# Building the scaled and unscaled transposed unit vectors for the attention scores: work split between Vector and Scalar engines, and the waits around it

A Trainium2 kernel in raw Bass, reviewed for correctness before it was run.

## The reference

~~~python
import numpy as np
import jax
import jax.numpy as jnp
def _softmax(x, axis=-1):
    return jax.nn.softmax(x, axis=axis)
def _gelu(x):
    return jax.nn.gelu(x, approximate=True)
def _silu(x):
    return jax.nn.silu(x)
def _sigmoid(x):
    return jax.nn.sigmoid(x)
def _layernorm(x, axis=-1, eps=1e-05):
    m = jnp.mean(x, axis=axis, keepdims=True)
    v = jnp.var(x, axis=axis, keepdims=True)
    return (x - m) / jnp.sqrt(v + eps)
def _scatter_add(tgt, idx, src, axis=0):
    return tgt.at[idx].add(src)
def _segment_sum(src, seg, n):
    return jax.ops.segment_sum(src, seg, n)
kernel_name = 'mk_gnn_resnorm_d2_gnn_r32_673f43'
def setup_inputs(seed: int=0):
    np.random.seed(seed)
    _w = jnp.asarray
    def _rec_inputs():
        import jax
        import jax.numpy as jnp
        _gk = jax.random.key(seed)
        x = 0.5001 + 0.2887 * jax.random.normal(jax.random.fold_in(_gk, 1), (3125, 128), jnp.float32)
        _s = jax.random.randint(jax.random.fold_in(_gk, 2), (50000,), 0, 3125, jnp.int32)
        _d = jax.random.randint(jax.random.fold_in(_gk, 3), (50000,), 0, 3125, jnp.int32)
        _loop = jnp.arange(3125, dtype=jnp.int32)
        src = jnp.concatenate([_s, _d, _loop])
        dst = jnp.concatenate([_d, _s, _loop])
        _o = jnp.argsort(dst, stable=True)
        src = src[_o]
        dst = dst[_o]
        edge_type_9 = jax.random.randint(jax.random.fold_in(_gk, 12), (103125,), 0, 9, jnp.int32)
        return (x, src, dst, edge_type_9)
    x, src, dst, edge_type_9 = _rec_inputs()
    def _L0_gnn_setup():
        import jax, jax.numpy as jnp
        import numpy as np
        N_NODES = 50000
        HIDDEN = 128
        N_REL = 9
        N_LAYERS = 3
        N_EDGES = 18750
        key = jax.random.key(seed)
        k1, k2, k3, k4, k5 = jax.random.split(key, 5)
        edge_index = jax.random.randint(k1, (2, N_EDGES), 0, N_NODES, dtype=jnp.int64 if jax.config.jax_enable_x64 else jnp.int32)
        edge_type = jax.random.randint(k2, (N_EDGES,), 0, N_REL, dtype=edge_index.dtype)
        embeddings = jax.random.uniform(k3, (N_NODES, HIDDEN), dtype=jnp.float32)
        weights = jax.random.uniform(k4, (N_LAYERS, N_REL, HIDDEN, HIDDEN), dtype=jnp.float32)
        biases = jax.random.uniform(k5, (N_LAYERS, N_REL, HIDDEN), dtype=jnp.float32)
        return {'edge_index': edge_index, 'edge_type': edge_type, 'embeddings': embeddings, 'weights': weights, 'biases': biases}
    _L0_gnn_all = _L0_gnn_setup()
    _L0_gnn_in = {k: v for k, v in _L0_gnn_all.items() if k in ('weights', 'biases')}
    del _L0_gnn_all
    def _L1_gnn_setup():
        import jax, jax.numpy as jnp
        import numpy as np
        N_NODES = 1250
        N_EDGES = 20000
        D_FEAT = 128
        key = jax.random.key(seed)
        k1, k2, k3, k4 = jax.random.split(key, 4)
        x = jax.random.normal(k1, (N_NODES, D_FEAT), dtype=jnp.float32)
        beta = jax.random.uniform(k2, (1,), dtype=jnp.float32)
        row = jax.random.randint(k3, (N_EDGES,), 0, N_NODES)
        col = (row + 1 + jax.random.randint(k4, (N_EDGES,), 0, N_NODES - 1)) % N_NODES
        edge_index = jnp.stack([row, col]).astype(jnp.int64)
        return {'x': x, 'beta': beta, 'edge_index': edge_index}
    _L1_gnn_all = _L1_gnn_setup()
    _L1_gnn_in = {k: v for k, v in _L1_gnn_all.items() if k in ('beta',)}
    del _L1_gnn_all
    return {'x': x, 'src': src, 'dst': dst, 'edge_type_9': edge_type_9, 'L0_gnn_weights': _L0_gnn_in['weights'], 'L0_gnn_biases': _L0_gnn_in['biases'], 'L1_gnn_beta': _L1_gnn_in['beta']}
def reference(x, src, dst, edge_type_9, L0_gnn_weights, L0_gnn_biases, L1_gnn_beta):
    import jax
    import jax.numpy as jnp
    def _L0_gnn_ref(edge_index, edge_type, embeddings, weights, biases):
        import jax, jax.numpy as jnp
        import numpy as np
        N_NODES = 50000
        HIDDEN = 128
        N_REL = 9
        N_LAYERS = 3
        N_EDGES = 18750
        L = weights.shape[0]
        N = embeddings.shape[0]
        dest = edge_index[0]
        src = edge_index[1]
        out = embeddings
        for l in range(L):
            X = jnp.einsum('ne,ref->rnf', out, weights[l])
            msg = X[edge_type, src] + biases[l][edge_type]
            hidden = jax.ops.segment_sum(msg, dest, num_segments=N)
            if l + 1 < L:
                hidden = jax.nn.relu(hidden)
            out = hidden
        return out
    def _L1_gnn_ref(x, beta, edge_index):
        import jax, jax.numpy as jnp
        import numpy as np
        N_NODES = 1250
        N_EDGES = 20000
        D_FEAT = 128
        num_nodes = x.shape[0]
        row, col = (edge_index[0], edge_index[1])
        loop = jnp.arange(num_nodes, dtype=row.dtype)
        row = jnp.concatenate([row, loop])
        col = jnp.concatenate([col, loop])
        norm = jnp.linalg.norm(x, axis=1)
        alpha = jnp.sum(x[row] * x[col], axis=1) / (norm[row] * norm[col])
        alpha = alpha * beta[0]
        amax = jax.ops.segment_max(alpha, row, num_segments=num_nodes)
        alpha = jnp.exp(alpha - amax[row])
        denom = jax.ops.segment_sum(alpha, row, num_segments=num_nodes)
        alpha = alpha / denom[row]
        out = jax.ops.segment_sum(alpha[:, None] * x[col], row, num_segments=num_nodes)
        return out
    edge_index = jnp.stack([src, dst])
    x = _layernorm(x + _L0_gnn_ref(edge_index, edge_type_9, x, L0_gnn_weights, L0_gnn_biases), axis=-1)
    x = _layernorm(x + _L1_gnn_ref(x, L1_gnn_beta, edge_index), axis=-1)
    return x
_drawn_inputs = setup_inputs
def setup_inputs(seed=0):
    import zlib
    import numpy as np
    out = dict(_drawn_inputs(seed))
    spreads = {}
    factors = {}
    for name, (base, spread) in spreads.items():
        noise = np.random.default_rng([zlib.crc32(name.encode()), seed]).standard_normal(out[name].shape)
        drawn = base * np.exp(spread * noise) if base else spread * noise
        out[name] = jnp.asarray(drawn.astype(out[name].dtype))
    for name, factor in factors.items():
        out[name] = (out[name] * factor).astype(out[name].dtype)
    return out
~~~

## The kernel before

This version failed with a data race:

~~~text
PsumBankConflict: PSUM bank conflict (core 0): Activation READ(ps) and the earlier DVE READ(ps) both use PSUM bank 0, partitions 0-31, and nothing orders them: the earlier instruction is DVE instruction #9093 and engine Activation is only synchronized with DVE instructions through #9090. Two engines may not access one 2048-byte PSUM bank within the same 32-partition quadrant at the same time, reads included and whether or not their bytes overlap (here partitions 0-127 on DVE and 0-127 on Activation): the bank is one single-ported RAM per partition and the hardware does not arbitrate. On trn2 the NEFF runs to completion and NRT reports TRAINIUM_NC_ERROR_TYPE_PSUM_COLLISION (NRT_EXEC_COMPLETED_WITH_ERR, code 1004), a colliding read can return corrupted data and a colliding Activation or DVE write is mostly dropped; measured for every pairing of a PE write, an Activation read or write and a DVE read or write in one block, clean across quadrants and across banks. Order the two with a semaphore wait, or put them on different banks. (neuron-cc's scheduler fences such pairs, in a pass concourse does not run; Tile serializes the accesses to each PSUM bank.)
[cut]
~~~

Parts that the change does not touch are left out, as marked.

~~~python
from contextlib import ExitStack
import concourse.bass as bass
from concourse import mybir
F32 = mybir.dt.float32
BF16 = mybir.dt.bfloat16
F16 = mybir.dt.float16
I32 = mybir.dt.int32
I16 = mybir.dt.int16
ALU = mybir.AluOpType
ACT = mybir.ActivationFunctionType
AX = mybir.AxisListType
P = 128
U = 8
HALF = 4
RB = 102
GR = 28
BODY = 56
SLOTS = 4
BIG = 1.0e30
EPS = 1e-05
X0 = 6
KR = 4
ROW_BIT = 15
DIGIT = 11
def gnn_program(nc, x, src, dst, edge_type, weights, biases, beta, out):
    N, D = x.shape
    E = src.shape[0]
    L, R = weights.shape[0], weights.shape[1]
    NB = -(-N // P)
    NP = NB * P
    LAST = N - (NB - 1) * P
    RF = R * D
    ET = -(-E // (P * U)) * U
    FULL = E // ET
    REST = E - FULL * ET
    assert D == P and FULL == P - 1
    MB = -(-N // RB)
    NK = MB + 1
    PAD_ROW = MB * RB
    NT = -(-((E + MB * (P - 1)) // P) // BODY) * BODY
    TURNS = NT // BODY
    KW = NT + GR
    HALVES = GR // 2
    PUTS = {-(-HALVES * n // SLOTS) - 1: n + 1 for n in range(1, BODY // HALVES + 1)}
    CP = 304
    EP = ET - CP
    HW = NT // 2
    ROW_SHIFT = 19
    ROW_MUL = -(-(1 << ROW_SHIFT) // RB)
    BLOCK_SHIFT = 10
    BLOCK_MUL = -(-(1 << BLOCK_SHIFT) // NB)
    JB = 5
    JOINT_MUL = -(-(1 << BLOCK_SHIFT) // JB)
# ... lines 54 to 60 left out
    XC = RF // G3
    XU = 5
    XB = 3
    XQ = NB * XC
    assert NB % XU == 0 and RF % G3 == 0
    XN = NB // XU
    BANKS = -(-NP // 512)
    assert BANKS == 7
    WIDTH = [min(512, NP - 512 * c) for c in range(BANKS)]
    CG = NB // JB
    CW = JB * RB
    assert CG <= 8 - XB and CW <= 512 and SLOTS * RB <= 512
    CB = 20
    CTURNS = -(-NT // CB)
    CQ = CTURNS * CB
    assert (L - 1) * TURNS < CTURNS < L * TURNS and CB % 2 == 0 and CQ < KW
    PARTS = [[] for _ in range(BODY)]
    for n in range(CG * CB):
        PARTS[n * BODY // (CG * CB)].append((n // CG, n % CG))
    SC = 448
    SN = -(-N // SC)
    SW = SN * SC
    SK = NB * SN
    assert SN == BANKS
    table = nc.dram_tensor("scattered_edges", (P * NT, 1), I32, kind="Internal").ap()
    xt = nc.dram_tensor("x_of_type", (R * NP, D), F32, kind="Internal").ap()
    counts = nc.dram_tensor("edge_counts", (NB, P, NP), F32, kind="Internal").ap()
    absent = nc.dram_tensor("edge_absent", (NB, P, NP), BF16, kind="Internal").ap()
    with ExitStack() as ctx:
        def sb(name, shape, dt=F32):
            return ctx.enter_context(nc.sbuf_tensor(name, shape, dt))
        def sem(name):
            return ctx.enter_context(nc.semaphore(name))
        nodes = sb("nodes", [P, NB, D])
        wsb = sb("wsb", [P, L * R, D])
        bias = sb("bias", [P, L * RF])
        hB = sb("hB", [P, NP])
        ident = sb("ident", [P, P])
        negi = sb("negi", [P, P], BF16)
# ... lines 100 to 109 left out
        ends = sb("ends", [P, MB], I32)
        betab = sb("betab", [P, 1])
        big = sb("big", [P, 1])
        idx = sb("idx", [P, GR], I32)
# ... lines 114 to 120 left out
        REGION = 26900
# ... lines 122 to 144 left out
        grow = part(GR * D).rearrange("p (u d) -> p u d", u=GR)
        hA = part(NP)
        xst = part(XU * RF).rearrange("p (u w) -> p u w", u=XU)
        cl = part(CG * P, BF16).rearrange("p (u w) -> p u w", u=2)
# ... lines 149 to 168 left out
        ps = ctx.enter_context(nc.psum_tensor("ps", [P, 8, 512], F32))
# ... lines 170 to 173 left out
        s_a = sem("s_a")
        s_t = sem("s_t")
        s_fill = sem("s_fill")
        s_scat = sem("s_scat")
# ... lines 178 to 203 left out
        s_bt = sem("s_bt")
        s_ut = sem("s_ut")
        s_mk = [sem(f"s_mk{u}") for u in range(3)]
        s_pa = sem("s_pa")
# ... lines 208 to 231 left out
        def _(dve):
# ... lines 233 to 256 left out
            step(nc_.tensor_copy(keyb, posi))
            step(nc_.tensor_scalar(posi, posi, float(MB - 1), -float(RB), ALU.min, ALU.mult))
            step(nc_.tensor_tensor(posi, srci, posi, ALU.add))
            step(nc_.scalar_tensor_tensor(out=word, in0=typei, scalar=float(NP), in1=dsti,
# ... lines 261 to 274 left out
            step(nc_.tensor_tensor(cnt, last, prev, ALU.subtract), "counts")
            dve.wait_ge(s_t, 2)
            step(nc_.tensor_copy(pre, ps[:, 0, 0:NK]))
            step(nc_.tensor_copy(tot, ps[:, 1, 0:NK]), "totals")
# ... lines 279 to 334 left out
            with dve.Fori(0, EP // U) as i:
                for u in range(U):
# ... lines 337 to 345 left out
                    if k == 1:
                        reg_wait(dve, s_cell, i * U + u)
                        take_few(1 - h, i * U + (h + 1) * KR)
            dve.wait_ge(s_t, 3)
            for n in range(2):
                nc_.tensor_scalar(blkt[:, n * HW:(n + 1) * HW], ps[:, 5 + n, 0:HW], float(RB), None, ALU.mult)
                nc_.tensor_scalar(b7[:, n * HW:(n + 1) * HW], ps[:, 5 + n, 0:HW], float(CG), 1.0,
                                  ALU.mult, ALU.add)
            nc_.memset(b7[:, NT:KW], CG * (MB - 1) + 1)
            step(nc_.memset(hA, 0.0))
            dve.wait_ge(s_put, KR + EP)
            for n in range(2):
# ... lines 358 to 373 left out
                nc_.tensor_scalar(cr[:, q % 2, :], iota_w[:, 0:CW], key2[:, bass.ds(k, 1)], None,
                                  ALU.is_equal).then_inc(s_co, 1)
            dve.wait_ge(s_srt, 16)
            g, v, w = gix[:, 0:NT], blk[:, 0:NT].bitcast(I32), tab[:, 0:NT]
            step(nc_.tensor_tensor(wide[:, 0:NT], wide[:, 0:NT], w, ALU.add))
            step(nc_.tensor_scalar(g, wide[:, 0:NT], -1.0, None, ALU.add))
            step(nc_.tensor_scalar(v, g, ROW_BIT, None, ALU.arith_shift_right))
            nc_.tensor_copy(rowf[:, 0:NT], v)
            step(nc_.tensor_scalar(g, g, (1 << ROW_BIT) - 1, None, ALU.bitwise_and))
            step(nc_.tensor_scalar(g, g, float(R * NP - 1), None, ALU.min))
            put_idx(0, 0)
            put_idx(HALVES, 1)
            step(nc_.tensor_copy(rowf[:, NT:KW], rowf[:, 0:GR]))
            for u in range(SLOTS):
                one_hot(u, u)
            nc_.tensor_copy(gix[:, NT:KW], gix[:, 0:GR])
            step(nc_.tensor_scalar(v, g, 7, None, ALU.arith_shift_right))
            step(nc_.tensor_scalar(w, v, float(BLOCK_MUL), None, ALU.mult))
            step(nc_.tensor_scalar(w, w, BLOCK_SHIFT, None, ALU.arith_shift_right))
            step(nc_.scalar_tensor_tensor(out=v, in0=w, scalar=-float(NB), in1=v, op0=ALU.mult, op1=ALU.add))
            step(nc_.tensor_scalar(w, v, float(JOINT_MUL), None, ALU.mult))
            step(nc_.tensor_scalar(w, w, BLOCK_SHIFT, None, ALU.arith_shift_right))
            step(nc_.scalar_tensor_tensor(out=v, in0=w, scalar=-float(JB), in1=v, op0=ALU.mult, op1=ALU.add))
            step(nc_.scalar_tensor_tensor(out=key2[:, 0:NT], in0=v, scalar=float(RB), in1=rowf[:, 0:NT],
                                          op0=ALU.mult, op1=ALU.add))
            step(nc_.tensor_scalar(wide[:, 0:NT], rowf[:, 0:NT], 0.0, 10000.0, ALU.min, ALU.mult))
            step(nc_.tensor_tensor(key2[:, 0:NT], key2[:, 0:NT], wide[:, 0:NT], ALU.add))
            step(nc_.tensor_scalar(wide[:, 0:NT], rowf[:, 0:NT], RB - 0.5, 10000.0, ALU.is_gt, ALU.mult))
            step(nc_.tensor_tensor(key2[:, 0:NT], key2[:, 0:NT], wide[:, 0:NT], ALU.add))
            nc_.memset(key2[:, NT:KW], -10000.0)
            nc_.memset(key1[:, NT:KW], 0.0)
            step(nc_.tensor_scalar(v, g, P - 1, None, ALU.bitwise_and))
            step(nc_.scalar_tensor_tensor(out=key1[:, 0:NT], in0=w, scalar=float(P), in1=v,
                                          op0=ALU.mult, op1=ALU.add))
            cell_hots(0, 0)
            def take_tiles(l, i, cells):
                first = NT * l
                for u in range(BODY):
                    n, t = divmod(u, SLOTS)
                    dve.wait_ge(s_used, i * BODY + (first + u + SLOTS + 1 - U + GR))
                    one_hot(u + SLOTS, i * BODY + (u + SLOTS))
                    for q, c in PARTS[u]:
                        if cells and c == 1:
                            dve.wait_ge(s_ct, i * CB + (CB * TURNS * l + q + 1))
                            cell_hots(q + 1, i * CB + (CB * TURNS * l + q + 1))
                    if t < SLOTS - 1:
                        continue
                    bs = values_of(dve, blkt, i * (BODY // SLOTS) + n, (MB - 1) * RB, SLOTS)
                    dve.wait_ge(s_used, i * BODY + (first + u + 1 + GR))
                    for t in range(SLOTS):
                        reg_wait(dve, s_add, i * BODY + (first + n * SLOTS + t + 2 * SLOTS))
                        h = hA[:, bass.ds(bs[t], RB)]
                        nc_.tensor_tensor(h, h, ps[:, 6 + n % 2, t * RB:(t + 1) * RB], ALU.add).then_inc(s_add, 1)
                    if n in PUTS:
                        put_idx(i * BODY + PUTS[n] * HALVES, PUTS[n] % 2)
            for l in range(L):
                if l:
                    dve.wait_ge(s_add, NT * l + 2 * SLOTS)
                    for n in range(XN):
                        nc_.tensor_scalar(hB[:, n * XU * P:(n + 1) * XU * P], hA[:, n * XU * P:(n + 1) * XU * P], 0.0,
                                          None, ALU.max).then_inc(s_feat, 1)
                    dve.wait_ge(s_feat, XN * l)
                    for q in range(XQ):
                        b, c, u = q // XC, q % XC, q // XC % XU
                        if c == 0 and XN * (l - 1) + b // XU:
                            dve.wait_ge(s_xd[u], 16 * (XN * (l - 1) + b // XU))
                        dve.wait_ge(s_xm, XQ * (l - 1) + q + 1)
                        nc_.tensor_tensor(xst[:, u, c * G3:(c + 1) * G3], ps[:, 5 + q % XB, 0:G3],
                                          bias[:, l * RF + c * G3:l * RF + (c + 1) * G3], ALU.add).then_inc(s_xe, 1)
                        if c == 1:
                            ins = nc_.memset(hA[:, b * P:(b + 1) * P], 0.0)
                    step(ins)
                full = min(TURNS, CTURNS - TURNS * l)
                with dve.Fori(0, full) as i:
                    take_tiles(l, i, True)
                if full < TURNS:
                    with dve.Fori(full, TURNS) as i:
                        take_tiles(l, i, False)
            def moments(z, b):
                return nc_.bn_stats(stats[:, b, :], z[:, b, :])
            def gather_moments():
                for b in range(NB):
                    ins = nc_.bn_aggr(mv[:, b, :], stats[:, b, :])
                step(ins)
            T0 = 3
            for b in range(0, NB, 4):
                n = min(4, NB - b)
                dve.wait_ge(s_t, T0 + b // 4 + 1)
                ins = nc_.tensor_tensor(nodes[:, b:b + n, :].rearrange("p b d -> p (b d)"),
                                        nodes[:, b:b + n, :].rearrange("p b d -> p (b d)"),
                                        ps[:, b // 4, 0:n * P], ALU.add)
            step(ins, "added")
            for b in range(NB):
                ins = moments(nodes, b)
            step(ins)
            gather_moments()
            dev, rt = sm[:, 9, 0:NB], sm[:, 10, 0:NB]
            nc_.tensor_scalar(rt, mv[:, :, 1], float(D), None, ALU.mult)
            step(nc_.tensor_scalar(dev, mv[:, :, 1], EPS, None, ALU.add), "var0")
            dve.wait_ge(s_a, 1)
            nc_.reciprocal(mv[:, :, 1], dev)
            step(nc_.reciprocal(rt, rt))
            step(nc_.tensor_tensor(rt, rt, dev, ALU.mult), "lengths")
            for b in range(NB):
                ins = nc_.tensor_scalar(nodes[:, b, :], nodes[:, b, :], mv[:, b, 0:1], mv[:, b, 1:2],
                                        ALU.subtract, ALU.mult)
                if b % XU == XU - 1:
                    ins.then_inc(s_pl, 1)
            nc_.memset(run[:, SW:NP], 0.0)
            nc_.memset(dacc[:, SW:NP], 0.0)
            for b in range(0, NB, 4):
                n = min(4, NB - b)
                dve.wait_ge(s_t, T0 + 7 + b // 4 + 1)
                nc_.tensor_scalar(hA[:, b * P:(b + n) * P], ps[:, b // 4, 0:n * P], betab[:, 0:1],
                                  None, ALU.mult).then_inc(s_bt, 1)
            def cut(a, c):
                return a[:, c * SC:(c + 1) * SC]
            for k in range(SK):
                c = k % SN
                dve.wait_ge(s_pa, k + 1)
                if k < SN:
                    nc_.tensor_copy(cut(run, c), ps[:, k % 8, 0:SC]).then_inc(s_pm, 1)
                else:
                    dve.wait_ge(s_pm, k - SN + 1)
                    nc_.tensor_tensor(cut(run, c), cut(run, c), ps[:, k % 8, 0:SC], ALU.max).then_inc(s_pm, 1)
            for c in range(BANKS):
                n = WIDTH[c] // P
                dve.wait_ge(s_t, T0 + 14 + c + 1)
                step(nc_.tensor_reduce(top[:, 4 * c:4 * c + n],
                                       ps[:, c, 0:WIDTH[c]].rearrange("p (b m) -> p b m", b=n),
                                       AX.X, ALU.max, negate=True))
                nc_.tensor_tensor(spread[:, 512 * c:512 * c + WIDTH[c]].rearrange("p (b m) -> p b m", b=n),
                                  ident[:, :].unsqueeze(1).to_broadcast([P, n, P]),
                                  top[:, 4 * c:4 * c + n].unsqueeze(2).to_broadcast([P, n, P]),
                                  ALU.mult).then_inc(s_dg, 1)
            def shifted(k):
                dve.wait_ge(s_bp, k + 1)
                if k < SN:
                    dve.wait_ge(s_sh, k + 1)
                if k >= 3:
                    dve.wait_ge(s_be, k - 2)
                nc_.tensor_tensor(st[:, k % 3, :], ps[:, 7, 0:SC], cut(shift, k % SN), ALU.add).then_inc(s_bs, 1)
            def weighted(k):
                j = k // SN
                dve.wait_ge(s_be, k + 1)
                if k % SN == 0:
                    dve.wait_ge(s_cl[j % 3], 16 * (j // 3 + 1))
                if k >= 3:
                    dve.wait_ge(s_bv, k - 2)
                    dve.wait_ge(s_bd, k - 2)
                nc_.scalar_tensor_tensor(out=sw[:, k % 3, :], in0=se[:, k % 3, :], scalar=1.0,
                                         in1=cut(ct[:, j % 3, :], k % SN),
                                         op0=ALU.min, op1=ALU.mult).then_inc(s_bw, 1)
            def summed(k):
                dve.wait_ge(s_bw, k + 1)
                if k < SN:
                    nc_.tensor_copy(cut(dacc, k % SN), sw[:, k % 3, :]).then_inc(s_bd, 1)
                else:
                    dve.wait_ge(s_bd, k - SN + 1)
                    nc_.tensor_tensor(cut(dacc, k % SN), cut(dacc, k % SN), sw[:, k % 3, :],
                                      ALU.add).then_inc(s_bd, 1)
            for k in range(SK + 2):
                if k < SK:
                    shifted(k)
                if 0 <= k - 1 < SK:
                    weighted(k - 1)
                if k >= 2:
                    summed(k - 2)
            nc_.memset(ot[:, SW:NP], 0.0).then_inc(s_sum, 1)
            dve.wait_ge(s_t, T0 + 14 + 7 + 1)
            step(nc_.reciprocal(rden[:, :], ps[:, 7, 0:NB]))
            done = steps[0]
            for i in range(XN + 1):
                if i < XN:
                    for b in range(i * XU, (i + 1) * XU):
                        dve.wait_ge(s_t, T0 + 14 + 7 + 1 + b // 4 + 1)
                        ins = nc_.scalar_tensor_tensor(out=fin[:, b, :], in0=ps[:, b // 4, b % 4 * P:(b % 4 + 1) * P],
                                                       scalar=rden[:, b:b + 1], in1=nodes[:, b, :],
                                                       op0=ALU.mult, op1=ALU.add)
                    ins.then_inc(s_d, 1)
                    steps[0] += 1
                if i:
                    dve.wait_ge(s_d, steps[0] - (i < XN))
                    for b in range((i - 1) * XU, i * XU):
                        ins = moments(fin, b)
            step(ins)
            gather_moments()
            step(nc_.tensor_scalar(mv[:, :, 1], mv[:, :, 1], EPS, None, ALU.add), "var2")
            dve.wait_ge(s_a, 2)
            step(nc_.reciprocal(mv[:, :, 1], mv[:, :, 1]))
            for b in range(NB):
                ins = nc_.tensor_scalar(fin[:, b, :], fin[:, b, :], mv[:, b, 0:1], mv[:, b, 1:2],
                                        ALU.subtract, ALU.mult)
                if b % XU == XU - 1:
                    ins.then_inc(s_res, 1)
        @block.sync
        def _(sp):
            sp.wait_ge(s_d, marks["cleared"])
            for a, t in ((src, srci), (dst, dsti), (edge_type, typei)):
                for lo, hi in ((0, 112), (112, FULL)):
                    sp.dma_start(t[lo:hi, :], a[lo * ET:hi * ET].rearrange("(p t) -> p t", t=ET)).then_inc(s_edges, 16)
                sp.dma_start(t[FULL:P, 0:REST], a[FULL * ET:E].rearrange("(p t) -> p t", p=1)).then_inc(s_edges, 16)
            sp.dma_start(nodes[:, 0:NB - 1, :],
                         x[0:(NB - 1) * P, :].rearrange("(b p) d -> p b d", p=P)).then_inc(s_const, 16)
            sp.dma_start(nodes[0:LAST, NB - 1, :], x[(NB - 1) * P:N, :]).then_inc(s_const, 16)
            sp.dma_start(nodes[LAST:P, NB - 1, :], x[0:P - LAST, :]).then_inc(s_const, 16)
            sp.dma_start(wsb[:, :, :], weights.rearrange("l r e f -> e (l r) f")).then_inc(s_const, 16)
            sp.dma_start(bias[0:1, 0:RF], biases[0:1].rearrange("l r f -> l (r f)")).then_inc(s_const, 16)
            sp.dma_start(bias[:, RF:L * RF],
                         biases[1:L].rearrange("l r f -> (l r f)").partition_broadcast(P)).then_inc(s_const, 16)
            sp.dma_start(betab[:, :], beta.partition_broadcast(P)).then_inc(s_const, 16)
            sp.wait_ge(s_d, marks["filler"])
            cells = table.rearrange("(p t) w -> p (t w)", p=P)
            sp.dma_start(cells, tab[:, 0:NT]).then_inc(s_fill, 16)
            xv = xt.rearrange("(r n) d -> n r d", r=R)
            for q in range(NB * XC):
                b, c = q // XC, q % XC
                sp.wait_ge(s_x0e, q + 1)
                sp.dma_start(xv[b * P:(b + 1) * P, 3 * c:3 * c + 3, :],
                             x0[q % X0].rearrange("p (r d) -> p r d", r=3)).then_inc(s_x0d[q % X0], 16)
            sp.wait_ge(s_d, marks["columns"])
            sp.wait_ge(s_scat, 16 * CP)
            sp.dma_start(tab[:, 0:NT], cells).then_inc(s_srt, 16)
            for l in range(1, L):
# ... lines 598 to 612 left out
            for i in range(XN):
                sp.wait_ge(s_res, i + 1)
                lo, hi = i * XU, min((i + 1) * XU, NB - 1)
                sp.dma_start(out[lo * P:hi * P, :].rearrange("(b p) d -> p b d", p=P),
                             fin[:, lo:hi, :]).then_inc(s_out, 16)
# ... lines 618 to 664 left out
        def _(pe):
            pe.wait_ge(s_pool, 11)
            pe.wait_ge(s_const, 112)
            def count_edges():
                pe.wait_ge(s_d, marks["counts"])
                pe.matmul(ps[:, 0, 0:NK], ltri, sm[:, 1, :], start=True, stop=True).then_inc(s_t, 1)
                pe.matmul(ps[:, 1, 0:NK], ones[:, :], sm[:, 1, :], start=True, stop=True).then_inc(s_t, 1)
            def turn_nodes(c):
                if c >= 2:
                    pe.wait_ge(s_x0c, c - 1)
                for b in range(4 * c, min(4 * c + 4, NB)):
                    mm = pe.transpose(ps[:, 2 + c % 2, (b % 4) * P:(b % 4 + 1) * P], nodes[:, b, :], ident[:, :])
                mm.then_inc(s_x0t, 1)
            def first_x(b):
                pe.wait_ge(s_x0c, b // 4 + 1)
                for c in range(XC):
                    q = b * XC + c
                    if q >= 4:
                        pe.wait_ge(s_x0e, q - 3)
                    pe.matmul(ps[:, 4 + q % 4, 0:G3], ones[:, :], bias[:, c * G3:(c + 1) * G3],
                              start=True, stop=False)
                    pe.matmul(ps[:, 4 + q % 4, 0:G3], hB[:, b * P:(b + 1) * P],
                              wsb[:, 3 * c:3 * c + 3, :].rearrange("p r d -> p (r d)"),
                              start=False, stop=True).then_inc(s_x0m, 1)
            turn_nodes(0)
            for b in range(NB):
                if b % 4 == 0 and b // 4 + 1 < BANKS:
                    turn_nodes(b // 4 + 1)
                if b == 12:
                    count_edges()
                first_x(b)
            pe.wait_ge(s_x0e, NB * XC)
            pe.wait_ge(s_d, marks["past"])
            past_t = gix[:, 0:NT].bitcast(F32)
            for n in range(2):
                mm = pe.matmul(ps[:, 5 + n, 0:HW], ones[0:MB - 1, :], past_t[0:MB - 1, n * HW:(n + 1) * HW],
                               start=True, stop=True)
            mm.then_inc(s_t, 1)
            def turn(source, ready=None):
                for b in range(NB):
                    if ready and b % 4 == 0:
                        ready(b // 4)
                    mm = pe.transpose(ps[:, b // 4, (b % 4) * P:(b % 4 + 1) * P], source(b), ident[:, :])
                    if b % 4 == 3 or b == NB - 1:
                        mm.then_inc(s_t, 1)
            pe.wait_ge(s_d, marks["totals"])
            for c in range(4):
                pe.matmul(ps[:, c, :], zerob[:, 0:P], zerob[:, :], start=True, stop=False,
                          skip_group_check=True)
            with pe.Fori(0, EP // U) as i:
                for u in range(U):
                    k = u % KR
                    pe.wait_ge(s_cell, i * U + (u + 1))
                    for d in range(2):
                        for n in range(2):
                            mm = pe.matmul(ps[:, 2 * d + n, 0:HW], oh_q[:, k, d, :],
                                           oh_s[:, k, n * HW:(n + 1) * HW], start=False, stop=False,
                                           skip_group_check=True)
                    mm.then_inc(s_put, 1)
            pe.wait_ge(s_d, marks["digits"])
            for c in range(CG):
                pe.matmul(ps[:, c, 0:CW], zerob[:, 0:P], zerob[:, 0:CW], start=True, stop=False,
                          skip_group_check=True)
            pe.matmul(ps[:, 0, 0:RB], diag[:, P:2 * P], diag[:, P:P + RB], start=False, stop=False,
                      skip_group_check=True)
            def use_tiles(l, i, cells):
                first = NT * l
                for u in range(BODY):
                    n, t = divmod(u, SLOTS)
                    pe.wait_ge(s_g[u % GR], i * (16 * BODY // GR) + 16 * ((first + u) // GR + 1))
                    pe.wait_ge(s_oh, i * BODY + (first + u + 1))
                    if t == 0:
                        pe.wait_ge(s_add, i * BODY + (first + u + SLOTS))
                    pe.matmul(ps[:, 6 + n % 2, t * RB:(t + 1) * RB], grow[:, u % GR, :], oh[:, u % U, 0:RB],
                              start=True, stop=True).then_inc(s_used, 1)
                    for q, c in PARTS[u] if cells else ():
                        k = i * CB + (CB * TURNS * l + q)
                        if c == 0:
                            ready = values_of(pe, b7, k, CG * (MB - 1) + 1, 1)[0]
                            pe.wait_ge(s_co, k + 1)
                        if c % 2 == 0:
                            reg_wait(pe, s_cz, ready + min(c + 1, CG - 1))
                        mm = pe.matmul(ps[:, c, 0:CW], cl[:, q % 2, c * P:(c + 1) * P], cr[:, q % 2, :],
                                       start=False, stop=False, skip_group_check=True)
                        if c == CG - 1:
                            mm.then_inc(s_ct, 1)
            for l in range(L):
                for q in range(XQ if l else 0):
                    b, c = q // XC, q % XC
                    pe.wait_ge(s_feat, XN * (l - 1) + b // XU + 1)
                    pe.wait_ge(s_xe, XQ * (l - 1) + q + 1)
                    pe.matmul(ps[:, 5 + q % XB, 0:G3], hB[:, b * P:(b + 1) * P],
                              wsb[:, l * R + 3 * c:l * R + 3 * c + 3, :].rearrange("p r d -> p (r d)"),
                              start=True, stop=True).then_inc(s_xm, 1)
                if l:
                    pe.wait_ge(s_xe, XB + XQ * l)
                full = min(TURNS, CTURNS - TURNS * l)
                with pe.Fori(0, full) as i:
                    use_tiles(l, i, True)
                if full < TURNS:
                    with pe.Fori(full, TURNS) as i:
                        use_tiles(l, i, False)
            pe.wait_ge(s_cz, CG + CG * MB)
            pe.wait_ge(s_add, NT * L + 2 * SLOTS)
            turn(lambda b: hA[:, b * P:(b + 1) * P])
            pe.wait_ge(s_d, marks["added"])
            turn(lambda b: unit[:, b, :], lambda c: pe.wait_ge(s_un, min(XN, (4 * c + 3) // XU + 1)))
            for k in range(SK):
                j, c = k // SN, k % SN
                if k < SN:
                    pe.wait_ge(s_bt, c + 1)
                    pe.wait_ge(s_ut, c + 1)
                if k >= 8:
                    pe.wait_ge(s_pm, k - 7)
                pe.matmul(ps[:, k % 8, 0:SC], hA[:, j * P:(j + 1) * P], hB[:, c * SC:(c + 1) * SC], start=True, stop=False)
                if c == 0:
                    pe.wait_ge(s_mk[j % 3], 16 * (j // 3 + 1))
                pe.matmul(ps[:, k % 8, 0:SC], negi[:, :], mk[:, j % 3, c * SC:(c + 1) * SC],
                          start=False, stop=True).then_inc(s_pa, 1)
            pe.wait_ge(s_pm, SK)
            turn(lambda b: run[:, b * P:(b + 1) * P])
            for c in range(BANKS):
                pe.wait_ge(s_dg, c + 1)
                pe.matmul(ps[:, c, 0:WIDTH[c]], ones[:, :], spread[:, 512 * c:512 * c + WIDTH[c]],
                          start=True, stop=True).then_inc(s_rp, 1)
            for k in range(SK + 2):
                j, c = k // SN, k % SN
                if k < SK:
                    if k:
                        pe.wait_ge(s_bs, k)
                    pe.matmul(ps[:, 7, 0:SC], hA[:, j * P:(j + 1) * P], hB[:, c * SC:(c + 1) * SC],
                              start=True, stop=True).then_inc(s_bp, 1)
                if k >= 2:
                    v = k - 2
                    j, c = v // SN, v % SN
                    pe.wait_ge(s_bw, v + 1)
                    if j == 0:
                        pe.wait_ge(s_sh, c + 1)
                    pe.matmul(ps[:, c, 0:SC], nodes[:, j, :], sw[:, v % 3, :], start=(j == 0), stop=(j == NB - 1),
                              skip_group_check=True).then_inc(s_bv, 1)
            pe.wait_ge(s_bs, SK)
            pe.wait_ge(s_bd, SK)
            for b in range(NB):
                mm = pe.matmul(ps[:, 7, b:b + 1], dacc[:, b * P:(b + 1) * P], ones[:, 0:1], start=True, stop=True)
            mm.then_inc(s_t, 1)
            pe.wait_ge(s_sum, 1)
            turn(lambda b: ot[:, b * P:(b + 1) * P], lambda c: pe.wait_ge(s_ot, min(SN, (512 * (c + 1) - 1) // SC + 1)))
        @block.scalar
        def _(act):
            def copy_turned(c):
                act.wait_ge(s_x0t, c + 1)
                n = min(4, NB - 4 * c)
                act.copy(hB[:, 4 * c * P:(4 * c + n) * P], ps[:, 2 + c % 2, 0:n * P]).then_inc(s_x0c, 1)
            copy_turned(0)
            for q in range(NB * XC):
                if q % (4 * XC) == 0 and q // (4 * XC) + 1 < BANKS:
                    copy_turned(q // (4 * XC) + 1)
                act.wait_ge(s_x0m, q + 1)
                if q >= X0:
                    act.wait_ge(s_x0d[q % X0], 16 * (q // X0))
                act.copy(x0[q % X0], ps[:, 4 + q % 4, 0:G3]).then_inc(s_x0e, 1)
            act.wait_ge(s_d, marks["ends"])
            def refill(c, b):
                at = {b * RB // P: P + b * RB % P, b * RB // P + 1: b * RB % P}
                own = [j for j in range(c * JB, (c + 1) * JB) if j in at and (at[j] >= P or at[j] > P - RB)]
                runs = [(c * JB, (c + 1) * JB)]
                if own:
                    runs = [(lo, hi) for lo, hi in ((c * JB, own[0]), (own[-1] + 1, (c + 1) * JB)) if lo < hi]
                for lo, hi in runs:
                    ins = act.copy(ps[:, c, (lo - c * JB) * RB:(hi - c * JB) * RB], zerob[:, 0:(hi - lo) * RB])
                for j in own:
                    ins = act.copy(ps[:, c, (j - c * JB) * RB:(j - c * JB + 1) * RB], diag[:, at[j]:at[j] + RB])
                ins.then_inc(s_cz, 1)
            for b in range(MB):
                end = values_of(act, ends, b, CQ + 1, 1, 1)[0]
                reg_wait(act, s_ct, end)
                if b:
                    act.wait_ge(s_cst, 32 * b)
                for c in range(CG):
                    act.copy(stage[:, CW * c:CW * (c + 1)], ps[:, c, 0:CW]).then_inc(s_cc, 1)
                    act.wait_ge(s_cc, CG * b + c + 1)
                    if b + 1 < MB:
                        refill(c, b + 1)
                    else:
                        act.sem_inc(s_cz, 1)
                act.activation(mkst, stage, ACT.Relu, bias=big[:, 0:1], scale=-BIG).then_inc(s_cm, 1)
                rows = slice(b * RB, (b + 1) * RB)
                act.dma_start(counts[:, :, rows].rearrange("j p m -> p j m"),
                              stage.rearrange("p (j m) -> p j m", m=RB)).then_inc(s_cst, 16)
                act.wait_ge(s_cm, b + 1)
                act.dma_start(absent[:, :, rows].rearrange("j p m -> p j m"),
                              mkst.rearrange("p (j m) -> p j m", m=RB)).then_inc(s_cst, 16)
            act.wait_ge(s_d, marks["var0"])
            act.activation(sm[:, 9:11, 0:NB], sm[:, 9:11, 0:NB], ACT.Sqrt).then_inc(s_a, 1)
            act.wait_ge(s_d, marks["lengths"])
            for i in range(XN):
                act.wait_ge(s_pl, i + 1)
                for b in range(i * XU, (i + 1) * XU):
                    ins = act.activation(unit[:, b, :], nodes[:, b, :], ACT.Copy, scale=sm[:, 10, b:b + 1])
                ins.then_inc(s_un, 1)
            for c in range(BANKS):
                act.wait_ge(s_t, 3 + 7 + c + 1)
                act.copy(hB[:, 512 * c:512 * c + WIDTH[c]], ps[:, c, 0:WIDTH[c]]).then_inc(s_ut, 1)
            for c in range(BANKS):
                act.wait_ge(s_rp, c + 1)
                act.copy(shift[:, 512 * c:512 * c + WIDTH[c]], ps[:, c, 0:WIDTH[c]]).then_inc(s_sh, 1)
            for k in range(SK):
                act.wait_ge(s_bs, k + 1)
                if k >= 3:
                    act.wait_ge(s_bw, k - 2)
                act.activation(se[:, k % 3, :], st[:, k % 3, :], ACT.Exp).then_inc(s_be, 1)
            for c in range(SN):
                act.wait_ge(s_bv, SK - SN + c + 1)
                act.copy(ot[:, c * SC:(c + 1) * SC], ps[:, c, 0:SC]).then_inc(s_ot, 1)
            act.wait_ge(s_d, marks["var2"])
            act.activation(mv[:, :, 1], mv[:, :, 1], ACT.Sqrt).then_inc(s_a, 1)
_INS = ['x', 'src', 'dst', 'edge_type_9', 'L0_gnn_weights', 'L0_gnn_biases', 'L1_gnn_beta']
def kernel(**inputs):
    import numpy as _np
    import concourse.bacc as _bacc
    from concourse import mybir as _mybir
    from concourse.bass_utils import run_bass_kernel_spmd as _run
    nc = _bacc.Bacc("TRN2", target_bir_lowering=False, num_devices=1)
    arrays, args = {}, []
    for name in _INS:
        a = _np.ascontiguousarray(inputs[name])
        arrays[f"in_{name}_dram"] = a
        args.append(nc.dram_tensor(f"in_{name}_dram", a.shape, _mybir.dt.from_np(a.dtype), kind="ExternalInput").ap())
    n, d = inputs['x'].shape
    args.append(nc.dram_tensor("out_0_dram", (n, d), _mybir.dt.float32, kind="ExternalOutput").ap())
# ... lines 895 to 898 left out
~~~

## The change

The second layer needs the transposed unit vectors twice: plain in `hB`, and multiplied by `beta` in `hA`. The Scalar engine copies each PSUM bank of transposes into `hB`. The Vector engine then forms `hA` from the `hB` chunk in SBUF, so each bank has only one reader. Because `s_bt` now follows `s_ut`, the tensor engine needs only the `s_bt` wait before its score matmuls.

~~~diff
--- before.py
+++ after.py
@@ -480,12 +480,11 @@
                 if b % XU == XU - 1:
                     ins.then_inc(s_pl, 1)
             nc_.memset(run[:, SW:NP], 0.0)
             nc_.memset(dacc[:, SW:NP], 0.0)
-            for b in range(0, NB, 4):
-                n = min(4, NB - b)
-                dve.wait_ge(s_t, T0 + 7 + b // 4 + 1)
-                nc_.tensor_scalar(hA[:, b * P:(b + n) * P], ps[:, b // 4, 0:n * P], betab[:, 0:1],
+            for c in range(BANKS):
+                dve.wait_ge(s_ut, c + 1)
+                nc_.tensor_scalar(hA[:, 512 * c:512 * c + WIDTH[c]], hB[:, 512 * c:512 * c + WIDTH[c]], betab[:, 0:1],
                                   None, ALU.mult).then_inc(s_bt, 1)
             def cut(a, c):
                 return a[:, c * SC:(c + 1) * SC]
             for k in range(SK):
@@ -772,9 +771,8 @@
             for k in range(SK):
                 j, c = k // SN, k % SN
                 if k < SN:
                     pe.wait_ge(s_bt, c + 1)
-                    pe.wait_ge(s_ut, c + 1)
                 if k >= 8:
                     pe.wait_ge(s_pm, k - 7)
                 pe.matmul(ps[:, k % 8, 0:SC], hA[:, j * P:(j + 1) * P], hB[:, c * SC:(c + 1) * SC], start=True, stop=False)
                 if c == 0:
~~~

## The check

The check is the build for the chip, then a run in the instruction-level simulator with its race detector on. The run must end, and the outputs must be finite and agree with the reference within bounds. The ways it can end:

A. it passes
B. a data race: two accesses to the same memory (SBUF, PSUM or DRAM) that nothing orders, a PSUM bank conflict among them
C. a semaphore race: a wait that different increments can meet, or an increment or clear that is not ordered with a wait and can change what the wait sees
D. deadlock or hang: instructions wait on each other for ever, whether the build finds the cycle, the simulator stops, or the run times out
E. NaN or inf turns up in an output or on the way
F. wrong values: finite, but they differ from the reference by more than the check allows
G. a read of memory that was never written or still holds another tile's data, or an access out of bounds
H. the build refuses the kernel: no space, an operand or instruction that the hardware rules do not allow, or a check of the builder such as low-precision accumulation
I. the chip stops the program with an error

## The review, before the run

**The reported conflict.** The old loop read `ps[:, b // 4, 0:n * P]` on DVE while ACT read the same bank for `hB`. Both were released by the same `s_t` value. The message numbers fit: ACT's last tie to DVE is the final `s_pl` (#9090). Two memsets follow (#9091, #9092), then the first scaling op is #9093. The Trainium skill's PSUM page states that two engines on one bank and quadrant collide, reads included. The new op has no PSUM operand, so this pair is gone.

**`hB`, ACT to DVE (new edge).** ACT writes `hB[:, 512 * c:512 * c + WIDTH[c]]` and increments `s_ut`. DVE does `dve.wait_ge(s_ut, c + 1)` and reads exactly that slice. Only ACT increments `s_ut`, seven times, and DVE waits for 1 to 7. While DVE reads chunk c, ACT writes later chunks, which are disjoint columns.

**`hB`, ACT to PE (direct wait removed).** This is the place that deserves the least trust. PE now waits only `pe.wait_ge(s_bt, c + 1)`. The c-th `s_bt` increment comes from a DVE op issued after its `s_ut` wait, so ACT copy c is finished. Matmul k = c < 7 reads columns up to 448(c+1), which is at most 512(c+1); c = 6 reads to 3136 of 3200. Later j come after `s_bt` reached 7.

The detector must follow a chain of two semaphores here. Earlier code already needs that: DVE reads banks 5 and 6 after `s_t` 3, ordered behind ACT's `x0` reads only through `s_x0e` and PE. The failing run got past that point.

**PSUM banks 0–6.** PE rewrites bank k for k < 7 after `s_bt >= k+1`, hence after ACT's read of bank k. Bank 7 at k = 7 has no pending reader. From k = 8, `s_pm >= k-7` covers DVE's read.

**`hA`.** Its earlier reader is the first `turn`, which DVE has passed through `s_t` T0+7 in the "added" loop. Blocks 4c to 4c+3 are written by chunk c. Matmuls with j = 0 need only chunk 0, and all seven chunks are finished before j = 1.

**Counts.** The old loop over `range(0, NB, 4)` with NB = 25 gave 7 increments of `s_bt`; `range(BANKS)` also gives 7. The widths are six of 512 and one of 128, as before. Any unseen waiter on `s_bt` still gets the same total.

**Deadlock.** ACT's `hB` loop waits on PE's `s_t`. PE's unit transposes wait on `s_un` from ACT, and ACT's unit loop waits on `s_pl`, which DVE issues before the new loop. DVE waiting on `s_ut` therefore closes no cycle.

**Operands and numerics.** `hB`, `hA` and `betab` are float32, start at partition 0 and match in shape. `hA` lies in the shared region and `hB` is its own tensor, so the two do not overlap. The product is the same float32 multiplication of the same copied value.

**Later code, not reached by the failing run.**
- Row max: DVE reads bank c, `s_dg` releases PE, `s_rp` releases ACT, and `s_sh` guards the accumulating matmul.
- Score bank 7 alternates on `s_bp` and `s_bs`.
- `ot`: `turn` waits `s_ot` of at least c+1 before bank c is overwritten, and DVE then reads behind `s_t`.
- No second DVE and ACT pair on one bank was found.

**Remaining doubt.** `dacc[:, SW:NP]` is zero, so `rden` is infinite on partitions 64–127 of block 24, and 0 × inf gives NaN there. Only 53 rows of that block are real, and `bn_stats` works per partition, so this stays in padding. The change does not touch it. A check on intermediate values could still object. Aliases in the omitted region lines and the omitted DMA waits for `mk` and `ct` cannot be read, but the change only delays `hA`.

Chances: A 86%, B 5%, C 1%, D 2%, E 2%, F 2%, G 1%, H 0.5%, I 0.5%.

Forecast: A

## The result

The version produced NaN or inf.

~~~text
NonfiniteError: rden has 64 nonfinite elements, 50%
~~~

## The repair

A later version passed the same check. Against the failing version:

~~~diff
--- before.py
+++ after.py
@@ -474,19 +474,19 @@
             nc_.reciprocal(mv[:, :, 1], dev)
             step(nc_.reciprocal(rt, rt))
             step(nc_.tensor_tensor(rt, rt, dev, ALU.mult), "lengths")
             for b in range(NB):
                 ins = nc_.tensor_scalar(nodes[:, b, :], nodes[:, b, :], mv[:, b, 0:1], mv[:, b, 1:2],
                                         ALU.subtract, ALU.mult)
                 if b % XU == XU - 1:
                     ins.then_inc(s_pl, 1)
             nc_.memset(run[:, SW:NP], 0.0)
-            nc_.memset(dacc[:, SW:NP], 0.0)
+            nc_.memset(dacc[:, SW:NP], 1.0)
             for c in range(BANKS):
                 dve.wait_ge(s_ut, c + 1)
                 nc_.tensor_scalar(hA[:, 512 * c:512 * c + WIDTH[c]], hB[:, 512 * c:512 * c + WIDTH[c]], betab[:, 0:1],
                                   None, ALU.mult).then_inc(s_bt, 1)
             def cut(a, c):
                 return a[:, c * SC:(c + 1) * SC]
             for k in range(SK):
                 c = k % SN
                 dve.wait_ge(s_pa, k + 1)
~~~

## Why

**The fault.** The denominator of a softmax is set to zero for the last 64 padded nodes, and its reciprocal is taken anyway. The line is `nc_.memset(dacc[:, SW:NP], 0.0)`. It stands unchanged in the version before and in the failing version.

**The arithmetic.** With N = 3125 and P = 128, `NB` is 25 and `NP` is 3200. With `SC` = 448, `SN` is 7 and `SW` is 3136. The memset therefore zeroes columns 3136 to 3199 of `dacc`, which is 64 columns on every partition.

Nothing fills those columns later. `summed` writes only `cut(dacc, k % SN)`, and its seven slices end at column 3136.

The tensor engine then forms the denominators with `pe.matmul(ps[:, 7, b:b + 1], dacc[:, b * P:(b + 1) * P], ones[:, 0:1], start=True, stop=True)`. Output partition m of column b is the sum of column `b * P + m` of `dacc` over the partitions. For b = 24 the block starts at column 3072, so the zeroed columns land on output partitions 64 to 127. Each of those sums is exactly 0.

`nc_.reciprocal(rden[:, :], ps[:, 7, 0:NB])` turns those 64 zeros into infinities in `rden[64:128, 24]`. That is the count in the message: "rden has 64 nonfinite elements, 50%".

The 50% fits 64 out of 128, which is the operand `scalar=rden[:, b:b + 1]` at b = 24. All of `rden` holds 128 × 25 = 3200 elements, of which 64 is 2%. The check therefore probably fired when the final `scalar_tensor_tensor` read that column, in the trip i = 4. The message names no instruction, so this is an inference.

Going on, `ot[:, SW:NP]` is zeroed as well, so the product on those partitions would be 0 × inf, which is NaN in `fin[64:128, 24, :]`.

**Why it appeared now.** The earlier version stopped at the PSUM bank conflict in the `hA` scaling loop, far ahead of the reciprocal. Moving that loop's operand from `ps` to `hB` removed the conflict and let the run go on to an older fault.

**The repair.** It is one constant: `nc_.memset(dacc[:, SW:NP], 1.0)`. If `ones` holds 1.0, each of those 64 denominators becomes 128 and its reciprocal 1/128. The same 64 rows of `fin` become 0 × 1/128 plus `nodes`, which is finite, because the tail of the last block was loaded with rows `x[0:P - LAST, :]`. No other line differs, and the repaired version passes, so this line decides.

It is a cure and not a mask: the division by zero no longer takes place. No real node is affected. The real rows of block 24 are partitions 0 to 52, and their columns are filled by `summed`. Columns 3125 to 3135 are padding too, but they lie below `SW`; the count of exactly 64 shows they gave finite reciprocals.

**What has nothing to do with it.** The `hA` scaling loop, its `s_ut` wait and the removed PE wait are the same in the failing and the passing version.

## On a chip

Only the checker objects, as far as the code shows: the infinities and the NaN stay on partitions 64 to 127 of block 24, and `out` has 3125 rows, so only partitions 0 to 52 of that block can be stored. The Trainium skill's page "VectorE: DVE Perf Modes" describes the partition lanes as independent with no path between them, the Scalar engine's Sqrt on `mv` works element by element, and no matmul or transpose reads `rden` or `fin` in the code shown. No chip run is shown.

## The review in hindsight

The review named the cause and chose another letter. It wrote: "`dacc[:, SW:NP]` is zero, so `rden` is infinite on partitions 64–127 of block 24, and 0 × inf gives NaN there." That is the fault, down to the 64 partitions.

The step that went wrong is the dismissal: "this stays in padding. The change does not touch it. A check on intermediate values could still object." Staying in padding closes the question whether these values make the output wrong. It does not close the question whether a non-finite value arises on the way, which the review had just shown to be certain.

"The change does not touch it" was no comfort either. The run of the version before had stopped at the `hA` scaling loop, so the reciprocal had never been reached, and the review itself listed later code as "not reached by the failing run". The memset, the denominator matmul and the reciprocal were all printed and settled the point before any run. E received 2%.

The ordering argument was right: the bank conflict is gone, and the `s_ut` to `s_bt` chain stands in the version that passes.

## What to carry to other kernels

When a change removes an early failure, review all the code after that point as untested, including lines that the change does not touch. Wherever a tile is padded to a block size, follow the fill value to every reciprocal: a pad of 0 in a denominator gives inf even if the padded rows are never stored. Choose a fill such as 1.0 that leaves the padded denominator nonzero, and check that no real row's result includes the fill. A proof that padding cannot reach the output does not show that a run with checks on intermediate values will pass.
